# A change to a kernel

A Trainium2 kernel in raw Bass. Each change is traced through the code before it is run; then its result is given, and at the end why.

## The inputs

From the reference program:

~~~python
kernel_name = 'mk_prb_d2_jaxref_r8_7fa0b8'
~~~

The reference program's inputs, by name, type and shape:

~~~text
L0_attn_x: float32 [8, 512, 128]
L0_attn_Wk: float32 [128, 128]
L0_attn_Wq: float32 [128, 128]
L0_attn_Wv: float32 [128, 128]
L0_attn_Wo: float32 [128, 128]
L0_attn_bo: float32 [128]
L0_attn_kln_w: float32 [8]
L0_attn_kln_b: float32 [8]
L0_attn_qln_w: float32 [8]
L0_attn_qln_b: float32 [8]
L0_ffn_norm_gamma: float32 [128]
L0_ffn_slot_norm_gamma: float32 [128]
L0_ffn_slot_embeds: float32 [8, 64, 128]
L0_ffn_w1: float32 [8, 128, 512]
L0_ffn_b1: float32 [8, 512]
L0_ffn_w2: float32 [8, 512, 128]
L0_ffn_b2: float32 [8, 128]
L1_attn_w_q12: float32 [128, 256]
L1_attn_w_k12: float32 [128, 256]
L1_attn_w_v: float32 [128, 128]
L1_attn_lambda_q1: float32 [128]
L1_attn_lambda_k1: float32 [128]
L1_attn_lambda_q2: float32 [128]
L1_attn_lambda_k2: float32 [128]
L1_ffn_ln1_weight: float32 [128]
L1_ffn_ln1_bias: float32 [128]
L1_ffn_ln2_weight: float32 [128]
L1_ffn_ln2_bias: float32 [128]
L1_ffn_qkv_weight: float32 [256, 128]
L1_ffn_proj_weight: float32 [128, 128]
L1_ffn_router_weight: float32 [128, 8]
L1_ffn_moe_w1: float32 [8, 128, 512]
L1_ffn_moe_w2: float32 [8, 512, 128]
~~~

## The kernel

This version passes the check below. Parts that the changes do not touch are left out, as marked.

~~~python
from contextlib import ExitStack
import concourse.bass as bass
from concourse import mybir
ALU = mybir.AluOpType
ACT = mybir.ActivationFunctionType
F32 = mybir.dt.float32
F32R = mybir.dt.float32r
BF16 = mybir.dt.bfloat16
I32 = mybir.dt.int32
X = mybir.AxisListType.X
P = 128
B, T, D = 8, 512, 128
NT = T // P
TILES = B * NT
H, HD = 16, 8
ES, EXP, SLOTS = 512, 8, 64
HID = 512
NJ = HID // P
EPS = 1e-5
NEG = -1.0e30
BIG = 3.0e38
PT_AT = (0, T, 2 * T - P, 3 * T - 3 * P)
KV, S1 = 8, 8
NA = TILES // 2
A_TURN_BANKS = (0, 1, 6, 7)
RW = D + 1
CAP = 1280
class Chain:
    def __init__(self, eng, sem):
        self.eng, self.sem, self.start, self.n, self.it, self.per = eng, sem, 0, 0, 0, 0
    def loop(self, it, per):
        self.start, self.n, self.it, self.per = self.start + self.n, 0, it, per
    def end_loop(self, times):
        assert self.n == self.per, (self.n, self.per)
        self.start, self.n, self.it, self.per = self.start + times * self.per, 0, 0, 0
    def link(self, ins):
        self.n += 1
        ins.then_inc(self.sem, 1)
        self.eng.wait_ge(self.sem, self.it * self.per + (self.start + self.n))
def at(half, par, per, n):
    return half * (2 * per) + (par * per + n)
G = 4
NG = H // G
SL = 32
class Rounds:
    def __init__(self, times, ahead, period, length, streams):
        items, self.early, self.period = [], set(), period
        for time, item in times:
            if time < ahead:
                time += length
                self.early.add(item)
            items.append((time, item))
        self.order = [item for _, item in sorted(items)]
        self.streams = {name: [x for x in self.order if belongs(x)] for name, belongs in streams.items()}
    def passed(self, stream, it, ahead, kind, g, i):
        item = (kind, g % self.period, i)
        names = self.streams[stream]
        back = ahead + g // self.period - (item in self.early)
        return it * len(names) + ((2 + back) * len(names) + names.index(item) + 1)
    def place_before(self, stream, item, step, first):
        names = self.streams[stream]
        n = names.index(item)
        if first:
            earlier = [x for x in names[n % step:n:step] if x in self.early]
            return (earlier[-1], False) if earlier else (None, False)
        if n >= step:
            return names[n - step], False
        return names[-1 - (len(names) - 1 - n) % step], True
    def value(self, stream, it, item, earlier):
        names = self.streams[stream]
        return it * len(names) + ((1 if earlier else 2) * len(names) + names.index(item) + 1)
class Skip:
    def __init__(self, rounds, eng, sem, stream, times=1):
        self.eng, self.sem, self.names, self.times = eng, sem, rounds.streams[stream], times
        self.early = rounds.early
        self.past(-len(self.names))
    def past(self, given):
        n = given
        while n < len(self.names) and (n < 0 or self.names[n] not in self.early):
            n += 1
        if n > given:
            if given > 0:
                self.eng.wait_ge(self.sem, self.times * (len(self.names) + given))
            self.eng.sem_inc(self.sem, self.times * (n - given))
    def after(self, item):
        self.past(self.names.index(item) + 1)
AHEAD = 16.2
PG = 2 * NG
def item_times():
    for g in range(PG):
        for i in range(8):
            yield 8 * g + i, ("q", g, i)
            yield 8 * g + i + 12.3, ("k", g, i)
        for kt in range(NT):
            yield 8 * g + 2 * kt + 14.9, ("m", g, kt)
            yield 8 * g + 2 * kt + 16.3, ("pv", g, kt)
        yield 8 * g - 11.2, ("K", g, 0)
        yield 8 * g - 4.8, ("Q", g, 0)
        yield 8 * g + 9.6, ("Z", g, 0)
        yield 8 * g + 22.4 + 16.3 - 15.5, ("O", g, 0)
        if g % NG == NG - 1:
            yield 8 * g + 24.0, ("A", g, 0)
            yield 8 * g + 28.0, ("W", g, 0)
B_ROUNDS = Rounds(item_times(), AHEAD, PG, 8 * PG, {
    "q": lambda x: x[0] == "q", "k": lambda x: x[0] == "k", "unit": lambda x: x[0] in "qk",
    "m": lambda x: x[0] == "m", "pv": lambda x: x[0] == "pv", "ot": lambda x: x[0] == "pv" and x[2] == NT - 1,
    "rows": lambda x: x[0] == "q" and x[2] == 7, "misc": lambda x: x[0] in "KQZOAW",
    "K0": lambda x: x[0] == "K" and x[1] % NG == 0, "K1": lambda x: x[0] == "K" and x[1] % NG == 1,
    "K2": lambda x: x[0] == "K" and x[1] % NG == 2, "K3": lambda x: x[0] == "K" and x[1] % NG == 3})
EARLY = B_ROUNDS.early
def pair_of_banks(unit):
    return B_ROUNDS.streams["unit"].index(unit) % 3
def c_item_times():
    for b in range(2):
        t0 = 8 * b
        yield t0 - 4.0, ("g", b, 0)
        yield t0 - 2.3, ("x", b, 0)
        for u in range(8):
            yield t0 + u, ("l", b, u)
            if u >= 4:
                yield t0 + u + 1.8, ("c", b, u)
            yield t0 + u + (2.4 if u < 4 else 3.1), ("u", b, u)
        yield t0 + 11.4, ("s", b, 0)
C_ROUNDS = Rounds(c_item_times(), 3.45, 2, 16, {
    "g": lambda x: x[0] == "g", "turn": lambda x: x[0] in "xu", "l": lambda x: x[0] == "l",
    "c": lambda x: x[0] == "c", "s": lambda x: x[0] == "s",
    "ta": lambda x: x[0] == "x" or (x[0] == "u" and x[2] < 4), "td": lambda x: x[0] == "u" and x[2] >= 4})
C_TURN_BANKS = (0, 1, 7)
LAMBDA_INIT = 0.8
DSCALE = float(D) ** -0.25
def d_item_times():
    for b in range(2):
        t0 = 8 * b
        yield t0 - 8.4, ("y", b, 0)
        yield t0 - 7.4, ("Y", b, 0)
        for m in range(4):
            yield t0 - 6.4 + m, ("P", b, m)
        yield t0 - 2.4, ("V", b, 0)
        for u in range(8):
            yield t0 + u, ("s", b, u)
        for t in range(NT):
            yield t0 + 2 * t + 2.95, ("c", b, t)
            yield t0 + 2 * t + 3.9, ("T", b, t)
            yield t0 + 2 * t + 5.6, ("w", b, t)
            yield t0 + 4.20 + 0.3 * t, ("gp", b, t)
            yield t0 + 8.80 + 0.45 * t, ("gv", b, t)
        yield t0 + 5.27, ("gm", b, 0)
        yield t0 + 6.10, ("ge", b, 0)
        yield t0 + 7.60, ("gs", b, 0)
        yield t0 + 10.60, ("gf", b, 0)
        yield t0 + 11.90, ("o", b, 0)
D_ROUNDS = Rounds(d_item_times(), 4.1, 2, 16, {
    "y": lambda x: x[0] == "y", "misc": lambda x: x[0] in "YPV", "s": lambda x: x[0] == "s",
    "c": lambda x: x[0] == "c", "T": lambda x: x[0] == "T", "w": lambda x: x[0] == "w", "o": lambda x: x[0] == "o"})
def g_item_times():
    for e in range(2):
        for c, (turn, hidden, output) in enumerate(((-2.5, 0, 2), (-1.5, 1, 4), (-0.8, 3, 5))):
            yield 6 * e + turn, ("t", e, c)
            yield 6 * e + hidden, ("h", e, c)
            yield 6 * e + output, ("y", e, c)
G_ROUNDS = Rounds(g_item_times(), 0, 2, 12, {
    "t": lambda x: x[0] == "t", "h": lambda x: x[0] == "h", "y": lambda x: x[0] == "y"})
FQ = 4
SEEN = ((0, 3, 4, 7), (1, 2, 5, 6))
def build(nc, x_in, wqkv_in, wo_in, bo_in, qlnw_in, qlnb_in, klnw_in, klnb_in, gam_in, sgam_in, slots_in,
# ... lines 166 to 168 left out
    with ctx:
        def sb(name, shape, dt=F32, at=None):
            return (at or ctx).enter_context(nc.sbuf_tensor(name, shape, dt))
        def sem(name):
            return ctx.enter_context(nc.semaphore(name))
        pair01 = [ctx.enter_context(nc.psum_tensor(f"banks{i}", [P, 2, 512], F32)) for i in range(4)]
        bank = [pair01[i // 2][:, i % 2, :] for i in range(8)]
# ... lines 176 to 185 left out
        eps = sb("eps", [P, 1])
        turns = sem("turns")
        s_x = [sem(f"x_in{c}") for c in range(4)]
        s_w = sem("weights_in")
# ... lines 190 to 211 left out
        memB = ctx.enter_context(ExitStack())
        Bm = lambda name, shape, dt=F32: sb("B_" + name, shape, dt, at=memB)
        identb = Bm("identb", [P, P], BF16)
        mask_q, mask_k = Bm("mask_q", [P, P], BF16), Bm("mask_k", [P, P])
# ... lines 216 to 226 left out
        orc = Bm("orc", [P, NT, G])
        atok = Bm("atok", [P, NT, D])
        aT = Bm("aT", [P, T])
        B_in, B_const = sem("B_ln_in"), sem("B_constants")
        B_ks, B_qs, B_v, B_bo = sem("B_k_split"), sem("B_q_split"), sem("B_v_padded"), sem("B_bo_added")
        B_mf, B_me = sem("B_misc_full"), sem("B_misc_empty")
        B_kp = [sem(f"B_kp{i}") for i in range(NG)]
        B_s1, B_mx, B_m = sem("B_scores_q"), sem("B_max"), sem("B_max_in_q")
        B_s2, B_ex = sem("B_scores_k"), sem("B_exp")
        B_md, B_pv, B_ot = sem("B_masked"), sem("B_pv"), sem("B_o_in_sbuf")
        B_end = sem("B_over")
        memB.close()
        memC = ctx.enter_context(ExitStack())
        C = lambda name, shape, dt=F32: sb("C_" + name, shape, dt, at=memC)
        ec = C("ec", [P, 4, 512])
        xc = C("xc", [P, NT, D])
        gam, sgam = C("gam", [P, D]), C("sgam", [P, D])
        se, sn = C("se", [P, 4, D]), C("sn", [P, 4, D])
        sns = C("sns", [P, 4, 3])
        snT = C("snT", [P, ES])
        xf = C("xf", [P, TILES + 2 * NT])
        xfa = C("xfa", [P, 3, TILES])
        xg = C("xg", [P, 2, NT, D])
        xgT = C("xgT", [P, 2, T])
        nmax = C("nmax", [P, 4])
        esum, ersum = C("esum", [P, 4]), C("ersum", [P, 4])
        disp = C("disp", [P, NT, ES])
        comb = C("comb", [P, 2, 4, T])
        slotsT = C("slotsT", [P, B, ES])
        w1, w2 = C("w1", [P, 2, HID]), C("w2", [P, 2, NJ, D])
        b1, b2 = C("b1", [P, EXP * NJ]), C("b2", [P, EXP])
        hT = C("hT", [P, NJ, 512])
        pair = C("pair", [P, B, P])
        csum, crs = C("csum", [P, TILES + 2 * NT]), C("crs", [P, TILES])
        eo = C("eo", [P, B, 4, D])
        cst = C("cst", [P, 2, 4, T])
        C_in = sem("C_weights_in")
        C_ss, C_sd, C_snp, C_sns = sem("C_sn_sq"), sem("C_sn_sd"), sem("C_snT_psum"), sem("C_snT_sbuf")
        C_sn = sem("C_sn_ready")
        C_xf = sem("C_xf_sd")
        C_xg = sem("C_xg_ready")
        C_tp, C_ta, C_td = sem("C_turned_in_psum"), sem("C_turned_act"), sem("C_turned_dve")
        C_lg, C_mx, C_ex, C_sc = sem("C_logits"), sem("C_max"), sem("C_exp"), sem("C_scaled")
        C_sp, C_ss2 = sem("C_slots_psum"), sem("C_slots_sbuf")
        C_w = [sem("C_w_even"), sem("C_w_odd")]
        C_cw = [sem("C_comb_stored_even"), sem("C_comb_stored_odd")]
        C_hp, C_hs = sem("C_hidden_psum"), sem("C_hidden_sbuf")
        C_ep, C_es = sem("C_expert_psum"), sem("C_expert_sbuf")
        C_pp, C_ps = sem("C_pair_psum"), sem("C_pair_sbuf")
        C_st, C_op, C_os = [sem("C_staged_even"), sem("C_staged_odd")], sem("C_out_psum"), sem("C_out_sbuf")
        C_crs = sem("C_sums_inverted")
        memC.close()
        comb_dram = nc.dram_tensor("comb_dram", (B, P, 4 * T), F32, kind="Internal").ap()
        memQ.close()
        memD = ctx.enter_context(ExitStack())
        Dm = lambda name, shape, dt=F32, at=memD: sb("D_" + name, shape, dt, at=at)
        y = Dm("y", [P, TILES + 2 * NT, D])
        ao = Dm("ao", [P, TILES, D])
        lnc = Dm("lnc", [P, 4])
        wproj, wr = Dm("wproj", [P, D]), Dm("wr", [P, EXP])
        od = Dm("od", [P, TILES, D])
        drs = Dm("drs", [P, TILES + 2 * NT])
        memD1 = ctx.enter_context(ExitStack())
        D1 = lambda name, shape, dt=F32: Dm(name, shape, dt, memD1)
        q1 = D1("q1", [P, TILES, 2 * D])
        wqkv1, wqk, wv = D1("wqkv1", [P, 2 * D]), D1("wqk", [P, 4 * D]), D1("wv", [P, D])
# ... lines 293 to 325 left out
        memF = ctx.enter_context(ExitStack())
        Fm = lambda name, shape, dt=F32: sb("F_" + name, shape, dt, at=memF)
        ha = Fm("ha", [P, TILES, D])
        aos = Fm("aos", [P, 2, NT, D])
# ... lines 330 to 354 left out
        CT = CAP // P
        CHUNKS = ((0, 4), (4, 4), (8, 2))
# ... lines 357 to 372 left out
        rows_dram = nc.dram_tensor("rows_dram", (EXP * CAP, RW), F32, kind="Internal").ap()
        y_dram = nc.dram_tensor("y_dram", (2 * B * T, D), F32, kind="Internal").ap()
        block = ctx.enter_context(nc.Block())
        @block.sync
        def _(sp):
# ... lines 378 to 388 left out
            def expert_weights(pr, par):
                sp.dma_start(w1[:, par, :], w1_in[bass.ds(pr * (2 * P) + par * P, P), :]).then_inc(C_w[par], 16)
                sp.dma_start(w2[:, par, :, :], w2_in[bass.ds(pr * (2 * HID) + par * HID, HID), :].rearrange(
                    "(j p) d -> p j d", p=P)).then_inc(C_w[par], 16)
            expert_weights(0, 0)
            expert_weights(0, 1)
            with sp.Fori(0, B // 2) as hb:
                for par in range(2):
                    sp.wait_ge(C_ta, C_ROUNDS.passed("ta", hb, False, "u", par, 3))
                    sp.dma_start(comb_dram[bass.ds(hb * 2 + par, 1)].squeeze(0),
                                 comb[:, par, :, :].rearrange("p m n -> p (m n)")).then_inc(C_cw[par], 16)
# ... lines 400 to 412 left out
            def spread_keys(it, first):
                skips = [Skip(B_ROUNDS, sp, B_kp[g], f"K{g}", 64) for g in range(NG)] if first else None
                for item in B_ROUNDS.streams["misc"]:
                    kind, g, _ = item
                    if kind != "K" or (first and item not in EARLY):
                        continue
                    sp.wait_ge(B_me, B_ROUNDS.passed("misc", it, item in EARLY, kind, g, 0))
                    for r in range(G):
# ... lines 421 to 423 left out
                    if first:
                        skips[g % NG].after(item)
            spread_keys(-1, True)
            with sp.Fori(0, B // 2) as it:
# ... lines 428 to 449 left out
            def load_weights(pr, par):
                sp.dma_start(gw1[:, par, :], mw1_in[bass.ds(pr * (2 * P) + par * P, P), :]).then_inc(G_w[par], 16)
                sp.dma_start(gw2[:, par, :, :], mw2_in[bass.ds(pr * (2 * HID) + par * HID, HID), :].rearrange(
                    "(j p) d -> p j d", p=P)).then_inc(G_w[par], 16)
            def load_rows(pr, par):
                sp.dma_start(xe[:, par, :, :], rows_dram[bass.ds(pr * (2 * CAP) + par * CAP, CAP), :].rearrange(
                    "(p n) d -> p n d", p=P)).then_inc(G_x[par], 16)
# ... lines 457 to 468 left out
                    sp.wait_ge(G_tp, G_ROUNDS.passed("t", pr - 1, False, "t", par, 2))
                    sp.wait_ge(G_id, at(pr, par, 1, 0) - 1)
                    load_rows(pr, par)
                    sp.wait_ge(G_yp, G_ROUNDS.passed("y", pr - 1, False, "y", par, 2))
                    load_weights(pr, par)
                    sp.wait_ge(G_zs[par], pr * (16 * CT))
                    sp.sem_inc(G_zf, 1)
            sp.wait_ge(G_x[0], 16 * (EXP // 2))
            sp.sem_inc(G_x[0], 16)
            sp.wait_ge(G_w[0], 32 * (EXP // 2))
            sp.sem_inc(G_w[0], 32)
            with sp.Fori(0, B) as b:
                sp.wait_ge(G_xr, b + 1)
                sp.dma_start(out[bass.ds(b * T, T), :].rearrange("(i p) d -> p i d", p=P),
                             x[:, bass.ds(b * NT, NT), :]).then_inc(s_out, 16)
            sp.wait_ge(s_out, 16 * B)
        @block.gpsimd
        def _(pool):
            g = nc.gpsimd
            own = Chain(pool, pool_own)
            g.memset(eps[:], EPS).then_inc(s_const, 1)
            own.link(g.memset(ident[:], 0.0))
            g.affine_select(out=ident[:], in_=ident[:], compare_op=ALU.not_equal, fill=1.0, base=0,
                            pattern=[[-1, P]], channel_multiplier=1).then_inc(s_const, 1)
            pool.wait_ge(C_ps, 8 + 2)
            for par in range(2):
                pool.wait_ge(C_cw[par], 16 * (B // 2) + 16)
            own.link(g.tensor_copy(identb[:], ident[:]))
            own.link(g.memset(mask_q[:], 0.0))
            own.link(g.memset(mask_k[:], 1.0))
            own.link(g.affine_select(out=mask_q[:], in_=mask_q[:], compare_op=ALU.is_ge, fill=NEG, base=0,
                                     pattern=[[-1, P]], channel_multiplier=1))
            own.link(g.affine_select(out=mask_k[:], in_=mask_k[:], compare_op=ALU.is_ge, fill=0.0, base=0,
                                     pattern=[[1, P]], channel_multiplier=-1))
            g.memset(qs[:].bitcast(F32), 0.0)
            own.link(g.memset(ks[:].bitcast(F32), 0.0))
            own.link(g.memset(vp[:], 0.0))
            g.memset(ks[:].bitcast(F32).rearrange("p a t (h s) -> p (a t h) s", s=SL)[:, :, 3 * HD:3 * HD + 2], 1.0)
            own.link(g.memset(vp[:].rearrange("p a t (h s) -> p (a t h) s", s=SL)[:, :, HD:HD + 1], 1.0))
            g.memset(kp[:].bitcast(F32), 0.0).then_inc(B_const, 1)
            pool.wait_ge(B_in, 16 * 4)
            pool.wait_ge(A_done, 1)
            for n in range(2):
                own.link(g.tensor_scalar(lnw[:, n].rearrange("p (h c) -> p h c", c=HD), ln8[:, n:n + 1, :].broadcast_to([P, H, HD]),
                                         float(HD) ** -0.5 if n == 0 else 1.0, 0.0, ALU.mult, ALU.add))
                own.link(g.tensor_scalar(lnb[:, n].rearrange("p (h c) -> p h c", c=HD), ln8[:, 2 + n:3 + n, :].broadcast_to([P, H, HD]),
                                         float(HD) ** -0.5 if n == 0 else 1.0, 0.0, ALU.mult, ALU.add))
            pool.wait_ge(B_const, 1)
            with pool.Fori(0, B // 2) as hb:
                own.loop(hb, 2 * 8)
                for par in range(2):
                    i0 = hb * (2 * NT) + par * NT
                    g_last = NG * par + NG - 1 - PG
                    for n, padded, ready in ((1, ks, B_ks), (0, qs, B_qs)):
                        pool.wait_ge(B_mf, B_ROUNDS.passed("misc", hb, False, "KZ"[1 - n], g_last, 0))
                        pool.sem_inc(turns, 1)
                        src = qkv[:, bass.ds(i0, NT), n * D:(n + 1) * D].rearrange("p t (h c) -> p t h c", c=HD)
                        dst = padded[:, par].rearrange("p t (h s) -> p (t h) s", s=SL)
# ... lines 527 to 535 left out
                        if n == 0:
                            high = high.rearrange("p h (a c) -> p h a c", a=2)
                        pool.sem_inc(turns, 1)
                        own.link(g.tensor_copy(high, flat.unsqueeze(2).broadcast_to([P, NT * H, 2, HD])))
                        low = dst[:, :, 2 * HD:3 * HD] if n == 0 else dst[:, :, HD:2 * HD]
                        g.tensor_tensor(low, flat, dst[:, :, 0:HD].bitcast(F32), ALU.subtract).then_inc(ready, 1)
                        pool.wait_ge(ready, hb * 2 + (par + 1))
                    pool.wait_ge(B_pv, B_ROUNDS.passed("pv", hb, False, "pv", g_last, NT - 1))
                    pool.sem_inc(turns, 1)
                    for t in range(NT):
                        ins = g.tensor_copy(vp[:, par, t, :].rearrange("p (h s) -> p h s", s=SL)[:, :, 0:HD],
# ... lines 547 to 551 left out
                    g.tensor_tensor(xb, xb, bo[:].unsqueeze(1).broadcast_to([P, NT, D]), ALU.add).then_inc(B_bo, 1)
            own.end_loop(B // 2)
            for ready in (B_ks, B_qs, B_v):
                pool.wait_ge(ready, B)
# ... lines 556 to 570 left out
            with pool.Fori(0, NT) as j:
                for par in range(2):
                    def at4(n):
                        return at(j, par, 4, n)
# ... lines 575 to 586 left out
                    g.tensor_tensor(sc[:].rearrange("p n t h -> p n t h"), sc[:],
                                    smx[:].unsqueeze(2).broadcast_to([P, 4, S1, H]), ALU.subtract).then_inc(D_sub, 1)
                    pool.wait_ge(D_se, at(j, par, 1, 1))
                    off = 0
# ... lines 591 to 645 left out
        def _(dve):
# ... lines 647 to 665 left out
            with dve.Fori(0, TILES // NA) as it:
                for step in range(NA + 4):
                    n = it * NA + step
                    if step < NA:
                        dve.wait_ge(A_xTp, n + 1)
                        v.tensor_scalar(xnA[:, step % 4, :], x[:, bass.ds(n, 1), :].squeeze(1),
                                        st[:, bass.ds(n, 1), 0], rstd[:, bass.ds(n, 1)],
                                        ALU.subtract, ALU.mult).then_inc(A_xn, 1)
                    if 3 <= step < NA + 3:
                        dve.wait_ge(A_qp, n - 3 + 5)
# ... lines 676 to 705 left out
            def dve_round_c(it, first):
                skips = {"g": Skip(C_ROUNDS, dve, C_xg, "g"), "l": Skip(C_ROUNDS, dve, C_mx, "l"),
                         "c": Skip(C_ROUNDS, dve, C_sc, "c"), "u": Skip(C_ROUNDS, dve, C_td, "td")} if first else None
                for item in C_ROUNDS.order:
# ... lines 710 to 713 left out
                    def wait(sem_, stream, *what):
                        dve.wait_ge(sem_, C_ROUNDS.passed(stream, it, ahead, *what))
                    if kind == "g":
                        wait(C_sp, "s", "s", b - 2, 0)
# ... lines 718 to 725 left out
                    elif kind == "l":
                        wait(C_lg, "l", "l", b, u)
                        v.tensor_reduce(nmax[:, u % 4:u % 4 + 1], bank[2 + u % 4][:], X, ALU.max, negate=True
                                        ).then_inc(C_mx, 1)
# ... lines 730 to 752 left out
            with dve.Fori(0, EXP // 2) as pr:
                for par in range(2):
# ... lines 755 to 757 left out
                    v.tensor_scalar(pair[:, :, par * SLOTS:(par + 1) * SLOTS],
                                    bank[4 + par][:].rearrange("p (b s) -> p b s", b=B),
                                    b2[:, bass.ds(pr * 2 + par, 1)], None, ALU.add).then_inc(C_es, 1)
            dve.wait_ge(C_crs, 1)
            with dve.Fori(0, B // 2) as hb:
# ... lines 763 to 769 left out
            def dve_round(it, first):
                skips = {"q": Skip(B_ROUNDS, dve, B_mx, "q"), "m": Skip(B_ROUNDS, dve, B_md, "m"), "rows": Skip(B_ROUNDS, dve, B_m, "rows")} if first else None
                def max_q(item):
                    _, g, i = item
                    qt, hp = divmod(i, 2)
                    dve.wait_ge(B_s1, B_ROUNDS.passed("q", it, item in EARLY, "q", g, i))
                    v.tensor_reduce(mneg[:, g % 2, qt, 2 * hp:2 * hp + 2], banks2[pair_of_banks(item)][:, :, 0:(qt + 1) * P],
                                    X, ALU.max, negate=True).then_inc(B_mx, 1)
                def max_rows(item):
                    _, g, i = item
                    dve.wait_ge(B_mx, B_ROUNDS.passed("q", it, item in EARLY, "q", g, i))
                    rows = qs[:, g // NG, :, :].rearrange("p t (h s) -> p t h s", s=SL)[:, :, G * (g % NG):G * (g % NG) + G, :]
                    own.link(v.tensor_copy(rows[:, :, :, 3 * HD], mneg[:, g % 2, :, :]))
                    v.tensor_tensor(rows[:, :, :, 3 * HD + 1], mneg[:, g % 2, :, :],
                                    rows[:, :, :, 3 * HD].bitcast(F32), ALU.subtract).then_inc(B_m, 1)
                def masked(item):
                    _, g, kt = item
                    dve.wait_ge(B_ex, B_ROUNDS.passed("k", it, item in EARLY, "k", g, 2 * kt + 1))
                    w = pt[:, :, PT_AT[kt]:PT_AT[kt] + P]
                    v.scalar_tensor_tensor(out=w, in0=w, scalar=BIG, in1=mask_k[:].unsqueeze(1).broadcast_to([P, G, P]),
                                           op0=ALU.min, op1=ALU.mult).then_inc(B_md, 1)
                def normalise(g):
                    dve.wait_ge(B_mf, B_ROUNDS.passed("misc", it, False, "O", g, 0))
                    o = bank[6][:].rearrange("p (t h s) -> p t h s", t=NT, h=G)
                    own.link(v.reciprocal(orc[:], o[:, :, :, HD]))
                    if g % NG == 0:
                        dve.wait_ge(B_mf, B_ROUNDS.passed("misc", it, False, "A", g - 1, 0))
                    c0 = (g % NG) * G * HD
                    own.link(v.tensor_tensor(
                        atok[:, :, c0:c0 + G * HD].rearrange("p t (h c) -> p t h c", c=HD),
                        o[:, :, :, 0:HD], orc[:].unsqueeze(3).broadcast_to([P, NT, G, HD]), ALU.mult))
                    dve.sem_inc(B_me, 1)
# ... lines 802 to 874 left out
            def dve_round_d(it, first):
                skips = {"s": Skip(D_ROUNDS, dve, D_mx, "s"), "c": Skip(D_ROUNDS, dve, D_df, "c"),
                         "o": Skip(D_ROUNDS, dve, D_oe, "o")} if first else None
                for item in D_ROUNDS.order:
# ... lines 879 to 881 left out
                    def wait(sem_, stream, *what):
                        dve.wait_ge(sem_, D_ROUNDS.passed(stream, it, item in D_ROUNDS.early, *what))
                    i0 = (it + (item in D_ROUNDS.early)) * (2 * NT) + b * NT
                    if kind == "s":
# ... lines 886 to 942 left out
            own.end_loop(B // 2)
            v.tensor_scalar(oms[:], oms[:], 1.0 / D, None, ALU.mult).then_inc(D_sq, 1)
            dve.wait_ge(D_rms, 1)
            own.link(v.reciprocal(drs[:, 0:TILES], oms[:]))
# ... lines 947 to 987 left out
                    def wide(small):
                        return small.unsqueeze(2).broadcast_to([P, 2 * NT, EXP])
                    def best(src, top, one_hot):
                        own.link(v.tensor_reduce(top, src, X, ALU.max))
                        own.link(v.tensor_tensor(ra[:, h], src, wide(top), ALU.is_equal))
                        own.link(v.tensor_tensor(ra[:, h], ra[:, h], desc[:].unsqueeze(1).broadcast_to([P, 2 * NT, EXP]),
                                                 ALU.mult))
                        own.link(v.tensor_reduce(r3[:, h], ra[:, h], X, ALU.max))
                        own.link(v.tensor_tensor(one_hot, ra[:, h], wide(r3[:, h]), ALU.is_equal))
# ... lines 997 to 1023 left out
            own.end_loop(B // FQ)
            v.tensor_tensor(e2[:], top2[:], top1[:], ALU.subtract).then_inc(F_d, 1)
            own.link(v.tensor_scalar(kept[:], row[:], float(EXP * CAP), None, ALU.is_lt))
            dve.wait_ge(F_e, 1)
# ... lines 1028 to 1038 left out
            def dve_round_g(it, first):
                skips = {"t": Skip(G_ROUNDS, dve, G_ts, "t"), "y": Skip(G_ROUNDS, dve, G_ys, "y")} if first else None
                for item in G_ROUNDS.order:
# ... lines 1042 to 1046 left out
                    if kind == "t":
                        dve.wait_ge(G_tp, G_ROUNDS.passed("t", it, ahead, "t", e, c))
                        dve.wait_ge(G_hp, NJ * G_ROUNDS.passed("h", it, ahead, "h", e - 2, c))
                        xe_c = xeT[:, 0:n * P]
                        own.link(v.tensor_scalar(xe_c, bank[6 + (3 * e + c) % 2][:, 0:n * P], lnc[:, 2:3], lnc[:, 3:4],
                                                 ALU.mult, ALU.add))
                        if c == 0:
                            dve.wait_ge(G_w[e], it * 32 + 32 * (1 + ahead))
                            dve.wait_ge(G_hp, NJ * G_ROUNDS.passed("h", it, ahead, "h", e - 2, 2))
                            own.link(v.tensor_copy(w1h[:, e, :], gw1[:, e, :]))
                            own.link(v.tensor_tensor(w1l[:, e, :], gw1[:, e, :], w1h[:, e, :].bitcast(F32), ALU.subtract))
                        cols = slice(n0 * P, (n0 + n) * P)
                        own.link(v.tensor_copy(xh[:, e, cols], xe_c))
                        v.tensor_tensor(xl[:, e, cols], xe_c, xh[:, e, cols].bitcast(F32), ALU.subtract).then_inc(G_ts, 1)
                        dve.wait_ge(G_ts, G_ROUNDS.passed("t", it, ahead, "t", e, c))
                    else:
                        dve.wait_ge(G_yp, G_ROUNDS.passed("y", it, ahead, "y", e, c))
                        if c == 0:
                            dve.wait_ge(G_zf, it * 2 + (e + 1))
                        v.tensor_copy(yo[:, e, n0:n0 + n, :], bank[4 + (3 * e + c) % 2][:, 0:n * D].rearrange(
                            "p (n d) -> p n d", d=D)).then_inc(G_ys, 1)
                    if first:
                        skips[kind].after(item)
            dve_round_g(-1, True)
            with dve.Fori(0, EXP // 2) as it:
                own.loop(it, 2 * (2 * 3 + 2))
                dve_round_g(it, False)
            own.end_loop(EXP // 2)
            with dve.Fori(0, B // 2) as hb:
                own.loop(hb, 2 * 2)
                for par in range(2):
                    dve.wait_ge(G_bk[par], hb * 32 + 32)
# ... lines 1079 to 1086 left out
                    dve.sem_inc(G_xr, 1)
            own.end_loop(B // 2)
        @block.scalar
        def _(act):
# ... lines 1091 to 1108 left out
                                     ).then_inc(A_sq, 1)
            act.wait_ge(A_ss, TILES + 4)
            a.activation(rst8[:], rst8[:], ACT.Sqrt, bias=eps[:, 0:1], scale=1.0 / HD).then_inc(A_sd, 1)
            act.wait_ge(C_ss, 1)
            a.activation(sns[:, :, 1], sns[:, :, 0], ACT.Sqrt).then_inc(C_sd, 1)
            a.activation(xfa[:, 0, :], st[:, 0:TILES, 1], ACT.Sqrt, scale=float(D)).then_inc(C_xf, 1)
            act.wait_ge(C_snp, 1)
            a.copy(snT[:], bank[0][:]).then_inc(C_sns, 1)
            for par in range(2):
                act.sem_inc(C_cw[par], 16)
            def act_round_c(it, first):
                skips = {"l": Skip(C_ROUNDS, act, C_ex, "l"), "s": Skip(C_ROUNDS, act, C_ss2, "s"),
                         "ta": Skip(C_ROUNDS, act, C_ta, "ta")} if first else None
                for item in C_ROUNDS.order:
                    kind, b, u = item
                    ahead = item in C_ROUNDS.early
                    if kind in "gc" or (kind == "u" and u >= 4) or (first and not ahead):
                        continue
                    def wait(sem_, stream, *what):
                        act.wait_ge(sem_, C_ROUNDS.passed(stream, it, ahead, *what))
                    if kind in "xu":
                        wait(C_tp, "turn", kind, b, u)
                        src = bank[C_TURN_BANKS[C_ROUNDS.streams["turn"].index(item) % 3]][:]
                        if kind == "x":
                            a.copy(xgT[:, b, :], src).then_inc(C_ta, 1)
                        else:
                            if u == 0:
                                act.wait_ge(C_cw[b], it * 16 + 16 * (1 + ahead))
                            a.copy(comb[:, b, :, u * P:(u + 1) * P], src.rearrange("p (m n) -> p m n", m=4)
                                   ).then_inc(C_ta, 1)
                    elif kind == "l":
                        wait(C_mx, "l", "l", b, u)
                        wait(C_tp, "turn", "u", b - (u < 4), (u - 4) % 8)
                        acc = csum[:, bass.ds((it + ahead) * (2 * NT) + b * NT + u, 1)] if u < 4 else esum[:, u % 4:u % 4 + 1]
                        a.activation(ec[:, u % 4, :], bank[2 + u % 4][:], ACT.Exp, bias=nmax[:, u % 4:u % 4 + 1],
                                     accum_out=acc).then_inc(C_ex, 1)
                    else:
                        wait(C_sp, "s", "s", b, 0)
                        a.copy(slotsT[:, bass.ds(it * 2 + b, 1), :].squeeze(1), bank[6][:]).then_inc(C_ss2, 1)
                    if first:
                        skips["ta" if kind in "xu" else kind].after(item)
            act_round_c(-1, True)
            with act.Fori(0, B // 2) as it:
                act_round_c(it, False)
            act.sem_inc(C_ep, 1)
            with act.Fori(0, EXP // 2) as pr:
                for par in range(2):
                    act.wait_ge(C_ep, at(pr, par, 1, 1))
                    for j in range(NJ):
# ... lines 1158 to 1164 left out
            act.wait_ge(C_ps, 8 + 2)
            for n, w in enumerate((qlnw_in, klnw_in, qlnb_in, klnb_in)):
                act.dma_start(ln8[:, n, :], w.partition_broadcast(P)).then_inc(B_in, 16)
            def act_round(it, first):
                skips = {n: Skip(B_ROUNDS, act, s_, n) for n, s_ in (("k", B_ex), ("ot", B_ot), ("misc", B_me))} if first else None
                def turned(item, dst):
                    kind, g, _ = item
                    act.wait_ge(B_mf, B_ROUNDS.passed("misc", it, item in EARLY, kind, g, 0))
                    if kind == "K":
                        act.wait_ge(B_kp[(g - 2) % NG], 64 * B_ROUNDS.passed(f"K{(g - 2) % NG}", it, item in EARLY, "K", g - 2, 0))
                    a.copy(dst, bank[6][:]).then_inc(B_me, 1)
                def expo(item):
                    _, g, i = item
                    kt, hp = divmod(i, 2)
                    act.wait_ge(B_s2, B_ROUNDS.passed("k", it, item in EARLY, "k", g, i))
                    act.wait_ge(B_pv, B_ROUNDS.passed("pv", it, item in EARLY, "pv", g - 1, kt))
                    w = T - kt * P
                    a.activation(pt[:, 2 * hp:2 * hp + 2, PT_AT[kt]:PT_AT[kt] + w], banks2[pair_of_banks(item)][:, :, 0:w],
                                 ACT.Exp).then_inc(B_ex, 1)
                def out_T(item):
                    _, g, kt = item
                    act.wait_ge(B_pv, B_ROUNDS.passed("pv", it, item in EARLY, "pv", g, kt))
                    a.copy(ot[:, g % 2, :], bank[7][:]).then_inc(B_ot, 1)
                for item in B_ROUNDS.order:
                    kind, g, i = item
                    if first and item not in EARLY:
                        continue
                    if kind == "k":
                        expo(item)
                        if first:
                            skips["k"].after(item)
                    elif kind == "pv" and i == NT - 1:
                        out_T(item)
                        if first:
                            skips["ot"].after(item)
                    elif kind in ("K", "Q", "Z", "A"):
                        turned(item, {"K": kt_[:, g % 2, :], "Q": qt1[:, g % 2, :], "Z": qt2[:, g % 2, :], "A": aT[:]}[kind])
                        if first:
                            skips["misc"].after(item)
            act.wait_ge(C_os, TILES + 4)
            act_round(-1, True)
# ... lines 1206 to 1228 left out
            def act_round_d(it, first):
                skips = {"y": Skip(D_ROUNDS, act, D_ys, "y"), "misc": Skip(D_ROUNDS, act, D_me, "misc"),
                         "s": Skip(D_ROUNDS, act, D_ex, "s"), "T": Skip(D_ROUNDS, act, D_te, "T")} if first else None
                for item in D_ROUNDS.order:
# ... lines 1233 to 1235 left out
                    def wait(sem_, stream, *what):
                        act.wait_ge(sem_, D_ROUNDS.passed(stream, it, item in D_ROUNDS.early, *what))
                    stream = "misc" if kind in "YPV" else kind
                    if kind == "y":
# ... lines 1240 to 1242 left out
                    elif kind in "YPV":
                        wait(D_mf, "misc", kind, b, n)
                        dst = {"Y": yT[:, b, :], "P": qk[:, b, n, :], "V": vt[:, b].rearrange("p t d -> p (t d)")}[kind]
                        a.copy(dst, bank[6 + D_ROUNDS.streams["misc"].index(item) % 2][:]).then_inc(D_me, 1)
                    elif kind == "s":
                        wait(D_tf, "T", "T", b - 1, n // 2)
# ... lines 1249 to 1255 left out
                    elif kind == "ge":
                        act.wait_ge(D_sub, at(it, b, 1, 1))
                        a.activation(sc[:], sc[:], ACT.Exp, scale=float(HD) ** -0.5).then_inc(D_se, 1)
                    if first and stream in skips:
                        skips[stream].after(item)
            act.wait_ge(D_wq, 2)
            act_round_d(-1, True)
# ... lines 1263 to 1288 left out
            def act_round_g(it, first):
                if first:
                    Skip(G_ROUNDS, act, G_hs, "h", NJ)
                    return
                for item in G_ROUNDS.order:
                    kind, e, c = item
                    if kind != "h":
                        continue
                    n = CHUNKS[c][1] * P
                    act.wait_ge(G_yp, G_ROUNDS.passed("y", it, False, "y", (3 * e + c - 2) // 3, (c - 2) % 3))
# ... lines 1299 to 1314 left out
        def _(pe):
            t_ = nc.tensor
            pe.wait_ge(s_const, 2)
            pe.wait_ge(A_wc, 1)
            pe.sem_inc(A_xTs, 4)
            pe.sem_inc(A_qs, 4)
            pe.wait_ge(A_wc, 1)
            with pe.Fori(0, TILES // NA) as it:
                for step in range(NA + 2):
                    n = it * NA + step
                    if step < NA:
                        pe.wait_ge(A_xn, n + 1)
                        pe.wait_ge(A_xTs, n + 1)
                        t_.transpose(bank[A_TURN_BANKS[step % 4]][:, 0:P], xnA[:, step % 4, :], ident[:]).then_inc(A_xTp, 1)
                    if step >= 2:
                        pe.wait_ge(A_xTs, n - 2 + 5)
                        pe.wait_ge(A_qs, n - 2 + 1)
                        t_.matmul(bank[2 + (step - 2) % 4][:, 0:3 * D], xTA[:, (step - 2) % 4, :], wqkv[:], start=True,
                                  stop=True).then_inc(A_qp, 1)
            pe.wait_ge(C_sn, 1)
            pe.wait_ge(A_xTs, TILES + 4)
            for i in range(4):
                ins = t_.transpose(bank[0][:, i * P:(i + 1) * P], sn[:, i, :], ident[:])
            ins.then_inc(C_snp, 1)
            pe.wait_ge(C_sns, 1)
            def pe_round_c(it, first):
                skips = {"turn": Skip(C_ROUNDS, pe, C_tp, "turn"), "l": Skip(C_ROUNDS, pe, C_lg, "l"),
                         "s": Skip(C_ROUNDS, pe, C_sp, "s")} if first else None
                for item in C_ROUNDS.order:
                    kind, b, u = item
                    ahead = item in C_ROUNDS.early
                    if kind in "gc" or (first and not ahead):
                        continue
                    def wait(sem_, stream, *what):
                        pe.wait_ge(sem_, C_ROUNDS.passed(stream, it, ahead, *what))
                    if kind in "xu":
                        before, earlier = C_ROUNDS.place_before("turn", item, 3, first)
                        if before:
                            by_act = before in C_ROUNDS.streams["ta"]
                            pe.wait_ge(C_ta if by_act else C_td,
                                       C_ROUNDS.value("ta" if by_act else "td", it, before, earlier))
                        if kind == "x":
                            wait(C_xg, "g", "g", b, 0)
                            blocks = [xg[:, b, t, :] for t in range(NT)]
                        else:
                            if u < 4:
                                wait(C_ex, "l", "l", b, u)
                            else:
                                wait(C_sc, "c", "c", b, u)
                            blocks = [ec[:, u % 4, m * P:(m + 1) * P] for m in range(4)]
                        dst = bank[C_TURN_BANKS[C_ROUNDS.streams["turn"].index(item) % 3]]
                        for n, blk in enumerate(blocks):
                            ins = t_.transpose(dst[:, n * P:(n + 1) * P], blk, ident[:])
                        ins.then_inc(C_tp, 1)
                    elif kind == "l":
                        before, earlier = C_ROUNDS.place_before("l", item, 4, first)
                        if before:
                            pe.wait_ge(C_ex, C_ROUNDS.value("l", it, before, earlier))
                        if u == 0:
                            wait(C_ta, "ta", "x", b, 0)
                        k = (u % 4) * P
                        left, right = (xgT[:, b, k:k + P], snT[:]) if u < 4 else (snT[:, k:k + P], xgT[:, b, :])
                        t_.matmul(bank[2 + u % 4][:], left, right, start=True, stop=True).then_inc(C_lg, 1)
                    else:
                        wait(C_td, "td", "u", b, 7)
                        wait(C_ss2, "s", "s", b - 1, 0)
                        for t in range(NT):
                            ins = t_.matmul(bank[6][:], xg[:, b, t, :], disp[:, t, :], start=(t == 0), stop=(t == NT - 1))
                        ins.then_inc(C_sp, 1)
                    if first:
                        skips["turn" if kind in "xu" else kind].after(item)
            pe_round_c(-1, True)
            with pe.Fori(0, B // 2) as it:
                pe_round_c(it, False)
            pe.wait_ge(C_ss2, 2 * (B // 2 + 2))
            pe.wait_ge(C_ex, 16 * (B // 2 + 2))
            pe.wait_ge(C_ta, 10 * (B // 2 + 2))
            pe.sem_inc(C_hs, 4)
            pe.sem_inc(C_es, 2)
            pe.sem_inc(C_ps, 2)
            with pe.Fori(0, EXP // 2) as pr:
                for par in range(2):
                    e = pr * (2 * SLOTS) + par * SLOTS
                    pe.wait_ge(C_w[par], pr * 32 + 32)
                    for j in range(NJ):
                        pe.wait_ge(C_hs, at(pr, par, NJ, j + 1))
                        t_.matmul(bank[j][:], w1[:, par, j * P:(j + 1) * P], slotsT[:, :, bass.ds(e, SLOTS)],
# ... lines 1402 to 1409 left out
                for bb in range(B):
# ... lines 1411 to 1413 left out
                    if bb % 4 == 3:
                        ins.then_inc(C_pp, 1)
            skips = {n: Skip(B_ROUNDS, pe, s_, n) for n, s_ in (("q", B_s1), ("k", B_s2), ("pv", B_pv), ("misc", B_mf))}
            pe.wait_ge(C_ps, 8 + 2)
            pe.sem_inc(C_os, 4)
# ... lines 1419 to 1429 left out
                def batches(item):
                    return it * 2 + (2 * (item in EARLY) + item[1] // NG + 1)
                def free_banks(item):
                    before, earlier = B_ROUNDS.place_before("unit", item, 3, first)
                    if before:
                        pe.wait_ge(B_mx if before[0] == "q" else B_ex,
                                   B_ROUNDS.value(before[0], it, before, earlier))
                    return pair_of_banks(item)
# ... lines 1438 to 1451 left out
                def scores_k(item):
                    _, g, i = item
                    kt, hp = divmod(i, 2)
                    ring = free_banks(item)
                    if i == 0:
                        pe.wait_ge(B_me, B_ROUNDS.passed("misc", it, item in EARLY, "Z", g, 0))
                    for h in range(2):
                        dst = banks2[ring][:, h, 0:T - kt * P]
                        ins = t_.matmul(dst, kp[:, g % NG, 2 * hp + h, kt * P:(kt + 1) * P], qt2[:, g % 2, kt * P:T],
                                        start=True, stop=True)
                    ins.then_inc(B_s2, 1)
# ... lines 1463 to 1543 left out
            def pe_round_d(it, first):
                skips = {"misc": Skip(D_ROUNDS, pe, D_mf, "misc"), "s": Skip(D_ROUNDS, pe, D_sf, "s"),
                         "T": Skip(D_ROUNDS, pe, D_tf, "T"), "w": Skip(D_ROUNDS, pe, D_wf, "w")} if first else None
                for item in D_ROUNDS.order:
# ... lines 1548 to 1550 left out
                    def wait(sem_, stream, *what):
                        pe.wait_ge(sem_, D_ROUNDS.passed(stream, it, item in D_ROUNDS.early, *what))
                    stream = "misc" if kind in "YPV" else kind
                    if kind in "YPV":
# ... lines 1555 to 1644 left out
            def pe_round_g(it, first):
# ... lines 1646 to 1649 left out
                for item in G_ROUNDS.order:
# ... lines 1651 to 1656 left out
                    if kind == "t":
                        if c == 0:
                            pe.wait_ge(G_x[e], it * 16 + 16 * (1 + ahead))
                        before, earlier = G_ROUNDS.place_before("t", item, 2, first)
                        if before:
# ... lines 1662 to 1716 left out
def kernel(**inputs):
    import numpy as np
    import concourse.bacc as bacc
    from concourse.bass_utils import run_bass_kernel_spmd
    nc = bacc.Bacc("TRN2", target_bir_lowering=False, num_devices=1)
    arrays = {k: np.ascontiguousarray(v) for k, v in host_args(inputs).items()}
    args = {k: nc.dram_tensor(k, v.shape, mybir.dt.from_np(v.dtype), kind="ExternalInput").ap()
            for k, v in arrays.items()}
    out = nc.dram_tensor("out", (B * T, D), F32, kind="ExternalOutput").ap()
    build(nc, *args.values(), out)
    r = run_bass_kernel_spmd(nc, [arrays], core_ids=[0])
    return r.results[0]["out"].reshape(B, T, D)
~~~

## The check

Each version is built for the chip and then run in the instruction-level simulator with its race detector on. The run must end, and the outputs must be finite and agree with the reference within bounds. A version can fail by a data race, a semaphore race, a deadlock, NaN or inf, wrong values, a read of memory that it has not written, or a refusal by the build. The simulator fills memory that was never written with NaN and refuses most reads of bytes that still belong to an earlier tile. The race detector takes semaphore waits and drains, with what follows from them, as order. Queue order serves between TensorE's matmuls and transposes, except in the row-tile case below; on another engine it does not order a compute instruction's write after an earlier compute instruction's read, whatever the distance. It also counts as data races, when nothing orders them, two engines on one PSUM bank and 32-partition quadrant, reads included; two matmuls from different row tiles of one tiling mode into one bank and quadrant; and two Pool instructions in which different Q7 cores both read or both write the same 16 partitions, the cores being counted from each operand's start partition. A wait on an engine's compute instruction covers its earlier compute instructions. Most reads of SBUF or PSUM bytes last written under another tensor's name are refused, padding included.

## Change 1, to the kernel above

~~~diff
--- before.py
+++ after.py
@@ -110,20 +110,21 @@
 EARLY = B_ROUNDS.early
 def pair_of_banks(unit):
     return B_ROUNDS.streams["unit"].index(unit) % 3
+GX = (5.1, 3.7)
 def c_item_times():
     for b in range(2):
         t0 = 8 * b
-        yield t0 - 4.0, ("g", b, 0)
-        yield t0 - 2.3, ("x", b, 0)
+        yield t0 - GX[0], ("g", b, 0)
+        yield t0 - GX[1], ("x", b, 0)
         for u in range(8):
             yield t0 + u, ("l", b, u)
             if u >= 4:
                 yield t0 + u + 1.8, ("c", b, u)
             yield t0 + u + (2.4 if u < 4 else 3.1), ("u", b, u)
-        yield t0 + 11.4, ("s", b, 0)
-C_ROUNDS = Rounds(c_item_times(), 3.45, 2, 16, {
+        yield t0 + 10.8, ("s", b, 0)
+C_ROUNDS = Rounds(c_item_times(), 2.85, 2, 16, {
     "g": lambda x: x[0] == "g", "turn": lambda x: x[0] in "xu", "l": lambda x: x[0] == "l",
-    "c": lambda x: x[0] == "c", "s": lambda x: x[0] == "s",
+    "c": lambda x: x[0] == "c", "s": lambda x: x[0] == "s", "x": lambda x: x[0] == "x",
     "ta": lambda x: x[0] == "x" or (x[0] == "u" and x[2] < 4), "td": lambda x: x[0] == "u" and x[2] >= 4})
 C_TURN_BANKS = (0, 1, 7)
 LAMBDA_INIT = 0.8
@@ -248,6 +249,8 @@
         xfa = C("xfa", [P, 3, TILES])
         xg = C("xg", [P, 2, NT, D])
         xgT = C("xgT", [P, 2, T])
+        xgh, xgl = C("xgh", [P, 2, T], F32R), C("xgl", [P, 2, T], F32R)
+        snh, snl = C("snh", [P, ES], F32R), C("snl", [P, ES], F32R)
         nmax = C("nmax", [P, 4])
         esum, ersum = C("esum", [P, 4]), C("ersum", [P, 4])
         disp = C("disp", [P, NT, ES])
@@ -263,6 +266,7 @@
         C_in = sem("C_weights_in")
         C_ss, C_sd, C_snp, C_sns = sem("C_sn_sq"), sem("C_sn_sd"), sem("C_snT_psum"), sem("C_snT_sbuf")
         C_sn = sem("C_sn_ready")
+        C_snr, C_xr = sem("C_snT_parts"), sem("C_xgT_parts")
         C_xf = sem("C_xf_sd")
         C_xg = sem("C_xg_ready")
         C_tp, C_ta, C_td = sem("C_turned_in_psum"), sem("C_turned_act"), sem("C_turned_dve")
@@ -490,6 +494,28 @@
             own.link(g.memset(ident[:], 0.0))
             g.affine_select(out=ident[:], in_=ident[:], compare_op=ALU.not_equal, fill=1.0, base=0,
                             pattern=[[-1, P]], channel_multiplier=1).then_inc(s_const, 1)
+            pool.wait_ge(C_sns, 1)
+            own.link(g.tensor_copy(snh[:], snT[:]))
+            g.tensor_tensor(snl[:], snT[:], snh[:].bitcast(F32), ALU.subtract).then_inc(C_snr, 1)
+            def pool_round_c(it, first):
+                skips = {"x": Skip(C_ROUNDS, pool, C_xr, "x")} if first else None
+                for item in C_ROUNDS.streams["x"]:
+                    kind, b, u = item
+                    ahead = item in C_ROUNDS.early
+                    if first and not ahead:
+                        continue
+                    pool.wait_ge(C_ta, C_ROUNDS.passed("ta", it, ahead, "x", b, 0))
+                    pool.wait_ge(C_lg, C_ROUNDS.passed("l", it, ahead, "l", b - 2, 7))
+                    pool.sem_inc(turns, 1)
+                    own.link(g.tensor_copy(xgh[:, b, :], xgT[:, b, :]))
+                    g.tensor_tensor(xgl[:, b, :], xgT[:, b, :], xgh[:, b, :].bitcast(F32), ALU.subtract).then_inc(C_xr, 1)
+                    if first:
+                        skips["x"].after(item)
+            pool_round_c(-1, True)
+            with pool.Fori(0, B // 2) as it:
+                own.loop(it, 2)
+                pool_round_c(it, False)
+            own.end_loop(B // 2)
             pool.wait_ge(C_ps, 8 + 2)
             for par in range(2):
                 pool.wait_ge(C_cw[par], 16 * (B // 2) + 16)
@@ -1130,6 +1156,7 @@
                         wait(C_tp, "turn", kind, b, u)
                         src = bank[C_TURN_BANKS[C_ROUNDS.streams["turn"].index(item) % 3]][:]
                         if kind == "x":
+                            wait(C_xr, "x", "x", b - 2, 0)
                             a.copy(xgT[:, b, :], src).then_inc(C_ta, 1)
                         else:
                             if u == 0:
@@ -1336,7 +1363,7 @@
             for i in range(4):
                 ins = t_.transpose(bank[0][:, i * P:(i + 1) * P], sn[:, i, :], ident[:])
             ins.then_inc(C_snp, 1)
-            pe.wait_ge(C_sns, 1)
+            pe.wait_ge(C_snr, 1)
             def pe_round_c(it, first):
                 skips = {"turn": Skip(C_ROUNDS, pe, C_tp, "turn"), "l": Skip(C_ROUNDS, pe, C_lg, "l"),
                          "s": Skip(C_ROUNDS, pe, C_sp, "s")} if first else None
@@ -1371,10 +1398,12 @@
                         if before:
                             pe.wait_ge(C_ex, C_ROUNDS.value("l", it, before, earlier))
                         if u == 0:
-                            wait(C_ta, "ta", "x", b, 0)
+                            wait(C_xr, "x", "x", b, 0)
                         k = (u % 4) * P
-                        left, right = (xgT[:, b, k:k + P], snT[:]) if u < 4 else (snT[:, k:k + P], xgT[:, b, :])
-                        t_.matmul(bank[2 + u % 4][:], left, right, start=True, stop=True).then_inc(C_lg, 1)
+                        for i, (x_, s_) in enumerate(((xgh, snh), (xgh, snl), (xgl, snh))):
+                            left, right = (x_[:, b, k:k + P], s_[:]) if u < 4 else (s_[:, k:k + P], x_[:, b, :])
+                            ins = t_.matmul(bank[2 + u % 4][:], left, right, start=(i == 0), stop=(i == 2))
+                        ins.then_inc(C_lg, 1)
                     else:
                         wait(C_td, "td", "u", b, 7)
                         wait(C_ss2, "s", "s", b - 1, 0)
~~~

### Trace

1. Hunks in order.
 - `GX = (5.1, 3.7)`, `s` at 10.8, ahead 2.85, new stream "x": order of all C rounds, turn banks 0/1/7, logits banks 2-5, bank 6.
 - New F32R tensors `xgh`, `xgl` [P,2,512] and `snh`, `snl` [P,512]: 12288 B per partition.
 - Semaphores `C_snr`, `C_xr`.
 - Pool block: splits `snT` and `xgT`, with `own` links, `turns`, waits on `C_sns`, `C_ta`, `C_lg`.
 - ACT: a `C_xr` wait before writing `xgT`.
 - PE: `C_sns` becomes `C_snr`; `C_ta` becomes `C_xr` at u=0; one fp32 matmul becomes three F32R matmuls in one bank.

2. The new order. Early items (time below 2.85) are g0, x0, l00, l01, l02, u00 (2.4). Sorted: g1 2.9, l03 3, u01 3.4, l04 4, x1 4.3, u02, l05, u03, c04, l06, c05, l07 7, u04 7.1, c06, l10 8, ..., u07 10.1, u10 10.4, s0 10.8, g0* 10.9, l13, u11, l14, x0* 12.3, ..., l17 15, u14 15.1, c16, l00* 16, ..., u17 18.1, u00* 18.4, s1 18.8.

3. Does `xg` reuse still line up? DVE `wait(C_sp, "s", "s", b - 2, 0)`: g0* resolves to s0 of the same trip, just before it in order (10.8 < 10.9). g1 at 2.9 needs the previous s1, at 18.8-16 = 2.8. PE's s0 waits `C_td` for u07, which DVE handled at 10.1, before g0*. No cycle. These waits also put DVE past s before u14 and u04, the next `disp` items by name; the DVE lines for them are left out.

4. Logits banks. Stream "l" is l03..l07, l10..l17, l00..l02. For l03, index 0, `names[-1 - 15 % 4]` is index 12, l17, and both use bank 5. The cycle holds. In the prologue l00-l02 have no earlier bank user, but l00 waits `C_xr`, then Pool on `C_ta`, ACT on `C_tp`, PE on `C_xg` from DVE. Earlier ACT and DVE work lies behind that chain.

5. Turn banks. The stream is u01, x1, u02, u03, u04..u07, u10, u11, x0*, u12..u17, u00*: 18 entries, divisible by 3. Prologue x0 (index 10) takes bank 1, u00 (index 17) bank 7. Question: in trip 0, x1 (index 1, bank 1) waits only on the skipped u16, so is ACT's read of prologue x0 ordered? Yes: PE already waited `C_xr` at l00, and Pool incremented that only after `C_ta` for x0. u02 (bank 7) names u00 itself on `C_ta`.

6. `C_sns` removed from PE. It ordered ACT's `a.copy(snT[:], bank[0][:])` before PE rewrites bank 0. PE now waits `C_snr` 1, incremented by the `snl` subtract, which follows `pool.wait_ge(C_sns, 1)`. The order is transitive, and the same wait covers `snh`, linked before the subtract.

7. `C_xr` values. Stream "x" is x1 (index 0), x0* (index 1). The Skip gives 2+1 = 3; prologue x0 makes 4; trip 0 makes 5 then 6; after four trips 12.
 - PE l00 ahead: back 0, it*2+6, so 4 in the prologue and 6 in trip 0. l10: it*2+5, so 5. All match.
 - ACT x0 ahead, b-2: back = 1-1-1 = -1, it*2+4: prologue 2 (given), trip 0 needs 4, the split of the data being overwritten. x1: it*2+3: trip 0 needs 3 (given), trip 1 needs 5, last trip 9. Each names exactly the previous reader of that `xgT` half.

8. WAR on `xgh`/`xgl`. Pool waits `C_lg` for l(b-2,7). The Skip gives 16+13 = 29, the prologue 32. x0 at trip 0: it*16+32+5 = 37, and l07 is the fifth l of trip 0. x1: it*16+29: trip 0 is given, trip 1 needs 45 = 32+13, l17 of trip 0. Prologue: 21, below 29. The Trainium skill's tensor engine page states that matmuls start and complete in program order, so the increment on the third matmul of l7 covers all earlier readers.

9. Could `C_xr` be a semaphore race? Only Pool increments it. Between two subtracts stands a linked `tensor_copy` whose wait covers the earlier subtract, so the second cannot count first. The skip increment is one `sem_inc`; `after` on x0 adds nothing, since n = given = 2.

10. Pool against itself. The Trainium skill's GPSIMD page says consecutive Pool instructions are no barrier between cores. Here every operand starts at partition 0, and copy to subtract is linked anyway. The old `xgh` half is read by a subtract that the intervening linked copy of the other half covers. The link count: ident memset 1, snh 2, prologue 3; `loop(it, 2)` starts at 3 with two links per trip; `end_loop(4)` gives 11. Later links continue from that.

11. Cycles through Pool? x0*: PE turns at 12.3, ACT copies, Pool splits, PE needs it at 16. Pool's `C_lg` needs l07 at 7. ACT's `C_xr` looks one round back. Pool previously sat waiting for `C_ps`, so the earlier work blocks nothing shown; `s_const` increments come before the new wait.

12. ACT exp: l00* waits C_tp for u14 (15.1), l03 for the previous u17 (18.1-16 = 2.1), l10 for u04 (7.1 < 8). In the prologue `u14` needs 18+14 = 32: Skip 28, x0 makes 29, then the skip raises it to 35. Fine. `C_cw` for u00*: it*16+32, and the store waits u03 of the same trip. Prologue 16 is given by `act.sem_inc(C_cw[par], 16)`.

13. End totals: `C_ta` 20+40 = 60, `C_ex` 32+64 = 96, `C_ss2` 4+8 = 12; each equals PE's wait. The extra last-trip items are x0, l00-l02, u00, so `csum` needs no more than its 40 columns.

14. Matmul legality. N = 512 fp32 outputs fill one bank; `start=(i == 0)`, `stop=(i == 2)`, with no other PE write between. Both operands are F32R, written as F32R by Pool from fp32, with no PSUM touched by Pool. High-high plus both cross terms drops only low times low, so the logits stay close to fp32.

15. Overlay. Tensors after `xgT` move up 12288 B. `crs`, `eo` and `cst`, used late in C, move away from early B tensors. Pool's B writes wait on `C_ps`, after all logits matmuls. Where phase A buffers lie is in lines left out.

16. Space. The printed C tensors sum to about 120.9 KB and become about 133.2 KB. The resident tensors (`x`, `qkv` and others) are declared in lines left out, so the total cannot be formed; this is the open risk.

17. Forecast: no printed line produces a fault. The riskiest new access is PE's read of `xgh`/`xgl` against Pool's rewrite, closed by `pool.wait_ge(C_lg, ...)` and `wait(C_xr, "x", "x", b, 0)`. A pass is expected, with SBUF space the main remaining doubt.

Verdict before the run: it passes the check (chance of passing: 82 in 100).

### Result

The version passed the check.

## Why change 1 passed

A near version deadlocked:

~~~text
DeadlockException: Deadlock detected!
simulate(): machine quiescent with 5 timeline(s) still parked — deadlock:
  Core 0: DVE waits for PE, PE waits for DVE.
  The program has branches, so an instruction said to be still to come may never run.
  Core 0: DVE is stuck at I-9971 (FusedRegOps, just before kernel.py:745): C_slots_psum (Sem162) is 4 and must be >= 5. PE I-7228 (Matmult, kernel.py:1410) would add 1, but comes 4 instructions after I-7224, where PE is stuck; 1 more instruction would add to it.
[cut]
~~~

From that version to this one:

~~~diff
--- before.py
+++ after.py
@@ -111,5 +111,5 @@
 def pair_of_banks(unit):
     return B_ROUNDS.streams["unit"].index(unit) % 3
-GX = (6.2, 4.6)
+GX = (5.1, 3.7)
 def c_item_times():
     for b in range(2):
@@ -122,6 +122,6 @@
                 yield t0 + u + 1.8, ("c", b, u)
             yield t0 + u + (2.4 if u < 4 else 3.1), ("u", b, u)
-        yield t0 + 11.4, ("s", b, 0)
-C_ROUNDS = Rounds(c_item_times(), 3.45, 2, 16, {
+        yield t0 + 10.8, ("s", b, 0)
+C_ROUNDS = Rounds(c_item_times(), 2.85, 2, 16, {
     "g": lambda x: x[0] == "g", "turn": lambda x: x[0] in "xu", "l": lambda x: x[0] == "l",
     "c": lambda x: x[0] == "c", "s": lambda x: x[0] == "s", "x": lambda x: x[0] == "x",
@@ -507,4 +507,5 @@
                     pool.wait_ge(C_ta, C_ROUNDS.passed("ta", it, ahead, "x", b, 0))
                     pool.wait_ge(C_lg, C_ROUNDS.passed("l", it, ahead, "l", b - 2, 7))
+                    pool.sem_inc(turns, 1)
                     own.link(g.tensor_copy(xgh[:, b, :], xgT[:, b, :]))
                     g.tensor_tensor(xgl[:, b, :], xgT[:, b, :], xgh[:, b, :].bitcast(F32), ALU.subtract).then_inc(C_xr, 1)
~~~

The tightest place is the order of `g`, `u` and `s`. DVE fills `xg` after `wait(C_sp, "s", "s", b - 2, 0)`; PE's `s` first does `wait(C_td, "td", "u", b, 7)`, which DVE must count. That rule comes from the code: DVE walks `C_ROUNDS.order`, so a `g` that needs this trip's `s` must come after that batch's u07.

In the near version, `GX = (6.2, 4.6)` puts early g0 at -6.2 + 16 = 9.8, before u07 at 10.1 and s0 at 11.4. In trip 0 its wait is 0 + (2 + 0)·2 + 0 + 1 = 5. The message shows exactly that: `C_slots_psum` is 4, the Skip's gift, and must be >= 5. PE I-7228, likely the last of s0's four matmuls, would add the 1, but PE is stuck at I-7224, likely on `C_td` for u07. The message says only that PE waits for DVE.

Here `GX = (5.1, 3.7)` puts g0 at 10.9, after u07 at 10.1 and after s0, now at 10.8. With 2.85, g1 at 2.9 is not early and needs the previous s1, at 2.8 in this trip's time. `GX` is what moves g0 past u07; that `GX` alone would do is not run.

On a chip. No chip run of this version is shown, and a pass in the simulator leaves that open.

The trace in hindsight. The forecast was right. Step 3 decided it: it found that g0* needs the same trip's s0, and that DVE handles u07 at 10.1 before g0* at 10.9. That is the relation the near version broke.

Step 5 is false in one place: x1 "waits only on the skipped u16". For index 1 of 18, `-1 - (18 - 1 - 1) % 3` is -2, which is index 16, u17; its increment is also given by the Skip, so the conclusion stands.

Step 13's list of extra last-trip items leaves out g0, which step 2 names as early; its `csum` conclusion stands, since in the printed code the l items index those columns.

The other counts hold on recount, among them 29, 32 and 37 for `C_lg`, 60, 96 and 12 at the end, and 120896 B growing to 133184 B.

Steps 15 and 16 rested on left-out lines. The pass settles for this build and simulator that the space fits and the overlay is clean.

To carry over. When a schedule time of a software-pipelined round is moved, list each engine's new order and check that no item which waits for another engine's step now precedes, on its own engine, an item that step waits for; here `g` against u07 and `s`.
